# A change to a kernel

A Trainium2 kernel in Tile for eight cores. Each change is traced through the code before it is run; then its result is given, and at the end why.

## The inputs

From the reference program:

~~~python
kernel_name = 'mk_seq_preln_d1_jaxref_r8_a76617'
~~~

The reference program's inputs, by name, type and shape, before any split over the cores:

~~~text
L0_attn_x: bfloat16 [8, 512, 128]
L0_attn_Wq: bfloat16 [128, 128]
L0_attn_bq: bfloat16 [128]
L0_attn_Wk: bfloat16 [128, 128]
L0_attn_bk: bfloat16 [128]
L0_attn_Wv: bfloat16 [128, 128]
L0_attn_bv: bfloat16 [128]
L0_attn_Wo: bfloat16 [128, 128]
L0_attn_bo: bfloat16 [128]
L0_attn_head_mask: bfloat16 [16]
L0_ffn_Wfc_s: bfloat16 [128, 512]
L0_ffn_bfc_s: bfloat16 [512]
L0_ffn_Wproj_s: bfloat16 [512, 128]
L0_ffn_bproj_s: bfloat16 [128]
L0_ffn_Wr: bfloat16 [128, 8]
L0_ffn_Wfc: bfloat16 [8, 128, 512]
L0_ffn_bfc: bfloat16 [8, 512]
L0_ffn_Wproj: bfloat16 [8, 512, 128]
L0_ffn_bproj: bfloat16 [8, 128]
~~~

## The kernel

This version passes the check below.

~~~python
import concourse.bass as bass
import concourse.tile as tile
from concourse import mybir
import numpy as np
import ml_dtypes
from concourse.masks import make_identity
_N_CORES = 8
F32 = mybir.dt.float32
BF16 = mybir.dt.bfloat16
I32 = mybir.dt.int32
U32 = mybir.dt.uint32
ALU = mybir.AluOpType
ACT = mybir.ActivationFunctionType
PSUM = bass.MemoryType.PSUM
H, D, C = 16, 8, 128
T = 512
NT = 4
E = 8
NE = E + 1
HID = 512
EPS = 1e-5
SCALE = 1.0 / (8.0 ** 0.5)
SHIFT = 64.0 / SCALE
(O_ID, O_INDK, O_INDQ, O_BLK, O_PERM, O_GM, O_KM, O_QC, O_KC) = (
    0, 128, 256, 768, 896, 1024, 1028, 1032, 1033)
N_CONST = 1034
def _constants():
    p = np.arange(128)
    a = np.zeros((128, N_CONST), np.float32)
    a[p, O_ID + p] = 1.0
    h, d = p // 8, p % 8
    g, j = h // 4, h % 4
    a[p, O_INDK + 32 * j + g] = 1.0
    a[p, O_INDQ + 128 * g + 32 * j + 8] = -0.5
    r = p % 32
    a[p[r < 4], O_BLK + (p - r + 8)[r < 4]] = 1.0
    a[p, O_PERM + 32 * j + d] = 1.0
    for k in range(4):
        a[g == k, O_GM + k] = 1.0
        a[r == k, O_KM + k] = -0.5
    a[r == 8, O_QC] = SHIFT
    a[r == 8, O_KC] = 1.0
    return a.astype(ml_dtypes.bfloat16)
def input_shard_spec():
    return {"L0_attn_x": (("core_a", "core_b", "hbm"), None, None)}
def kernel(tc, ins, outs):
    nc = tc.nc
    out = outs[0][:, :, :]
    ins = {k: v[tuple(slice(None) for _ in v.shape)] for k, v in ins.items()}
    x = ins["L0_attn_x"]
    Wfc, Wproj = ins["L0_ffn_Wfc"], ins["L0_ffn_Wproj"]
    consts_t = nc.inline_tensor(_constants(), name="consts_t")
    consts = consts_t[:, :]
    with (
        tc.tile_pool(name="const", bufs=1) as cst,
        tc.tile_pool(name="work", bufs=1) as wk,
        tc.tile_pool(name="ptile", bufs=6) as pp,
        tc.tile_pool(name="htile", bufs=4) as hp,
        tc.tile_pool(name="small", bufs=2) as sm,
        tc.tile_pool(name="psS", bufs=3, space=PSUM) as psS,
        tc.tile_pool(name="psA", bufs=2, space=PSUM) as psA,
    ):
        x_sb = cst.tile([128, NT, C], BF16, name="x_sb")
        nc.sync.dma_start(out=x_sb[:], in_=x[0].rearrange("(p n) c -> p n c", n=NT))
        cb = cst.tile([128, N_CONST], BF16, name="cb")
        nc.scalar.dma_start(out=cb[:], in_=consts)
        wnat = cst.tile([128, 4, C], BF16, name="wnat")
        for i, nm in enumerate(("Wq", "Wk", "Wv", "Wo")):
            eng = nc.scalar if i < 2 else nc.sync
            eng.dma_start(out=wnat[:, i, :], in_=ins["L0_attn_" + nm][:, :])
        bqk = cst.tile([128, 2], BF16, name="bqk")
        nc.gpsimd.dma_start(out=bqk[:, 0:1], in_=ins["L0_attn_bq"].rearrange("(p o) -> p o", o=1))
        nc.gpsimd.dma_start(out=bqk[:, 1:2], in_=ins["L0_attn_bk"].rearrange("(p o) -> p o", o=1))
        bv_b = cst.tile([128, C], BF16, name="bv_b")
        nc.sync.dma_start(out=bv_b[:], in_=ins["L0_attn_bv"].partition_broadcast(128))
        bo_b = cst.tile([128, C], BF16, name="bo_b")
        nc.sync.dma_start(out=bo_b[:], in_=ins["L0_attn_bo"].partition_broadcast(128))
        hm = cst.tile([128, H], BF16, name="hm")
        nc.sync.dma_start(out=hm[:], in_=ins["L0_attn_head_mask"].partition_broadcast(128))
        wfc = cst.tile([128, NE, HID], BF16, name="wfc")
        w0b = cst.tile([128, NE, HID], BF16, name="w0b")
        wpj = cst.tile([128, NE, 4, C], BF16, name="wpj")
        wr = cst.tile([128, E], BF16, name="wr")
        wr0 = cst.tile([128, E], BF16, name="wr0")
        bpj = cst.tile([NE, C], BF16, name="bpj")
        nc.sync.dma_start(out=wfc[:, 0, :], in_=ins["L0_ffn_Wfc_s"][:, :])
        nc.sync.dma_start(out=wfc[:, 1:NE, :], in_=Wfc.rearrange("e c h -> c e h"))
        nc.sync.dma_start(out=w0b[:, 0, :], in_=ins["L0_ffn_Wfc_s"][0, :].partition_broadcast(128))
        nc.sync.dma_start(out=w0b[:, 1:NE, :], in_=Wfc[:, 0, :].partition_broadcast(128))
        nc.sync.dma_start(out=wr[:], in_=ins["L0_ffn_Wr"][:, :])
        nc.sync.dma_start(out=wr0[:], in_=ins["L0_ffn_Wr"][0, :].partition_broadcast(128))
        nc.sync.dma_start(out=bpj[0:E, :], in_=ins["L0_ffn_bproj"][:, :])
        nc.sync.dma_start(out=bpj[E:NE, :], in_=ins["L0_ffn_bproj_s"].rearrange("(o c) -> o c", o=1))
        nc.sync.dma_start(
            out=wpj[:, 0, :, :], in_=ins["L0_ffn_Wproj_s"].rearrange("(p j) c -> p j c", j=4)
        )
        nc.sync.dma_start(
            out=wpj[:, 1:NE, :, :], in_=Wproj.rearrange("e (p j) c -> p e j c", j=4)
        )
        ident = cb[:, O_ID : O_ID + 128]
        pidx = cst.tile([128, 1], I32, name="pidx")
        nc.gpsimd.iota(pidx[:], [[0, 1]], base=0, channel_multiplier=1)
        eio = cst.tile([128, E], F32, name="eio")
        nc.gpsimd.iota(eio[:], [[1, E]], base=0, channel_multiplier=0, allow_small_or_imprecise_dtypes=True)
        v_aug = cst.tile([128, NT, H, 10], BF16, name="v_aug")
        nc.gpsimd.memset(v_aug[:, :, :, 8:10], 1.0)
        cfq = cst.tile([128, 2], F32, name="cfq")
        nc.vector.tensor_copy(cfq[:], cb[:, O_QC : O_QC + 2])
        wpad = cst.tile([128, 2, H, 32], BF16, name="wpad")
        nc.gpsimd.memset(wpad[:], 0.0)
        bqkf = cst.tile([128, 2], F32, name="bqkf")
        nc.vector.tensor_copy(bqkf[:], bqk[:])
        bmask = cst.tile([128, 2, 4], BF16, name="bmask")
        for i in range(2):
            nc.vector.tensor_scalar(
                bmask[:, i, :], cb[:, O_GM : O_GM + 4], bqkf[:, i : i + 1], None, ALU.mult
            )
        wT = cst.tile([128, 4, C], BF16, name="wT")
        pw = psA.tile([128, 4, C], BF16, name="pw", tag="aux")
        for i in range(4):
            nc.tensor.transpose(pw[:, i, :], wnat[:, i, :], ident)
        nc.vector.tensor_copy(wT[:], pw[:])
        nc.vector.tensor_copy(
            wpad[:, :, :, 0:8], wT[:, 0:2, :].rearrange("c w (h d) -> c w h d", d=D)
        )
        xh = wk.tile([128, NT, C], BF16, name="xh")
        st = sm.tile([128, NT, 6], F32, name="st")
        mv = sm.tile([128, NT, 2], F32, name="mv")
        for n in range(NT):
            nc.vector.bn_stats(st[:, n, :], x_sb[:, n, :])
            nc.vector.bn_aggr(mv[:, n, :], st[:, n, :])
        epsc = cst.tile([128, 1], F32, name="epsc")
        nc.vector.memset(epsc[:], EPS)
        lnv = sm.tile([128, NT], F32, name="lnv")
        rstd = sm.tile([128, NT], F32, name="rstd")
        nc.scalar.activation(lnv[:], mv[:, :, 1], ACT.Ln, bias=epsc[:], scale=1.0)
        nc.scalar.activation(rstd[:], lnv[:], ACT.Exp, scale=-0.5)
        for n in range(NT):
            nc.vector.tensor_scalar(
                xh[:, n, :], x_sb[:, n, :], mv[:, n, 0:1], rstd[:, n : n + 1], ALU.subtract, ALU.mult
            )
        px = psA.tile([128, NT, C], BF16, name="px", tag="aux")
        for n in range(NT):
            nc.tensor.transpose(px[:, n, :], xh[:, n, :], ident)
        xT = wk.tile([128, T], BF16, name="xT")
        nc.vector.tensor_copy(xT[:], px[:].rearrange("p n c -> p (n c)"))
        qk = psS.tile([128, 2, T], F32, name="qk", tag="S")
        nc.tensor.matmul(qk[:, 1, :], lhsT=wT[:, 1, :], rhs=xT[:], start=True, stop=True)
        nc.tensor.matmul(qk[:, 0, :], lhsT=wT[:, 0, :], rhs=xT[:], start=True, stop=True)
        sq = wk.tile([128, 2, T], BF16, name="sq")
        nc.scalar.activation(sq[:, 1, :], qk[:, 1, :], ACT.Square, bias=bqkf[:, 1:2], scale=1.0)
        nc.scalar.activation(sq[:, 0, :], qk[:, 0, :], ACT.Square, bias=bqkf[:, 0:1], scale=1.0)
        kn = psS.tile([128, T], F32, name="kn", tag="S")
        nc.tensor.matmul(kn[:], lhsT=cb[:, O_INDK : O_INDK + 128], rhs=sq[:, 1, :], start=True, stop=True)
        pb0 = psA.tile([128, 2, 4], F32, name="pb0", tag="aux")
        perm = cb[:, O_PERM : O_PERM + 128]
        nc.tensor.matmul(pb0[:], lhsT=perm, rhs=bmask[:], start=True, stop=True)
        bias0 = wk.tile([128, 2, 4], F32, name="bias0")
        nc.vector.tensor_scalar(bias0[:, 0, :], pb0[:, 0, :], cfq[:, 0:1], None, ALU.add)
        nc.vector.tensor_scalar(bias0[:, 1, :], pb0[:, 1, :], cfq[:, 1:2], None, ALU.add)
        km = sm.tile([128, 1], F32, name="km")
        nc.vector.tensor_reduce(km[:], kn[:], mybir.AxisListType.X, ALU.max)
        kmm = sm.tile([128, 4], BF16, name="kmm")
        nc.vector.tensor_scalar(kmm[:], cb[:, O_KM : O_KM + 4], km[:], None, ALU.mult)
        pb1 = psA.tile([128, 4], F32, name="pb1", tag="aux")
        nc.tensor.matmul(pb1[:], lhsT=cb[:, O_BLK : O_BLK + 128], rhs=kmm[:], start=True, stop=True)
        biasq = wk.tile([128, 4], F32, name="biasq")
        nc.vector.tensor_tensor(biasq[:], pb1[:], bias0[:, 0, :], ALU.add)
        qT = wk.tile([128, 4, T], BF16, name="qT")
        kT = wk.tile([128, 4, T], BF16, name="kT")
        def qkgroup(g):
            pool, tag = (psS, "S") if g == 0 else (psA, "aux")
            pk = pool.tile([128, T], F32, name="pk", tag=tag)
            lw = wpad[:, 1, 4 * g : 4 * g + 4, :].rearrange("c h d -> c (h d)")
            nc.tensor.matmul(pk[:], lhsT=lw, rhs=xT[:], start=True, stop=True)
            if g == 0:
                nc.scalar.activation(kT[:, g, :], pk[:], ACT.Identity, bias=bias0[:, 1, g : g + 1], scale=1.0)
            else:
                nc.vector.tensor_scalar(kT[:, g, :], pk[:], bias0[:, 1, g : g + 1], None, ALU.add)
            pq = pool.tile([128, T], F32, name="pq", tag=tag)
            lw = wpad[:, 0, 4 * g : 4 * g + 4, :].rearrange("c h d -> c (h d)")
            nc.tensor.matmul(pq[:], lhsT=lw, rhs=xT[:], start=True, stop=False)
            nc.tensor.matmul(
                pq[:], lhsT=cb[:, O_INDQ + 128 * g : O_INDQ + 128 * (g + 1)], rhs=sq[:, 0, :],
                start=False, stop=True,
            )
            nc.vector.tensor_scalar(qT[:, g, :], pq[:], biasq[:, g : g + 1], None, ALU.add)
        qkgroup(0)
        pv = psS.tile([128, NT, C], F32, name="pv", tag="S")
        for n in range(NT):
            nc.tensor.matmul(
                pv[:, n, :], lhsT=xT[:, n * 128 : (n + 1) * 128], rhs=wT[:, 2, :], start=True, stop=True
            )
        for n in range(NT):
            nc.vector.tensor_tensor(
                v_aug[:, n, :, 0:8],
                pv[:, n, :].rearrange("p (h d) -> p h d", d=D),
                bv_b[:].rearrange("p (h d) -> p h d", d=D),
                ALU.add,
            )
        for g in range(1, 4):
            qkgroup(g)
        xb = wk.tile([128, NT, C], F32, name="xb")
        for n in range(NT):
            nc.gpsimd.tensor_tensor(xb[:, n, :], x_sb[:, n, :], bo_b[:], ALU.add)
        nc.vector.tensor_tensor(wfc[:], wfc[:], w0b[:], ALU.subtract)
        nc.vector.tensor_tensor(wr[:], wr[:], wr0[:], ALU.subtract)
        nc.sync.dma_start(out=wfc[0:1, 0, :], in_=ins["L0_ffn_bfc_s"].rearrange("(o h) -> o h", o=1))
        nc.sync.dma_start(out=wfc[0:1, 1:NE, :], in_=ins["L0_ffn_bfc"].rearrange("(o e) h -> o e h", o=1))
        mine = [wk.tile([128, 2, C], BF16, name=f"mine{hf}") for hf in range(2)]
        every = [wk.tile([128, 8, 2 * C], BF16, name=f"every{hf}") for hf in range(2)]
        state = [dict() for _ in range(2)]
        def attention(hf):
            q0 = hf * 256
            o = psA.tile([128, 2, H, 9], F32, name=f"o{hf}", tag="aux")
            first = True
            for m in range(4):
                for jp in range(2):
                    for kp in range(2):
                        s = psS.tile([128, 4, 256], F32, name="s", tag="S")
                        for b in range(2):
                            j = 2 * jp + b
                            for k2 in range(2):
                                kt = 2 * kp + k2
                                nc.tensor.matmul(
                                    s[:, 2 * b + k2, :],
                                    lhsT=kT[32 * j : 32 * j + 32, m, kt * 128 : (kt + 1) * 128],
                                    rhs=qT[32 * j : 32 * j + 32, m, q0 : q0 + 256],
                                    start=True,
                                    stop=True,
                                )
                        p = pp.tile([128, 4, 256], BF16, name="p", tag="p")
                        nc.scalar.activation(p[:], s[:], ACT.Exp, scale=SCALE)
                        for b in range(2):
                            h = 4 * m + 2 * jp + b
                            for k2 in range(2):
                                kt = 2 * kp + k2
                                for qt in range(2):
                                    last = m == 3 and jp == 1 and kp == 1 and b == 1 and k2 == 1 and qt == 1
                                    nc.tensor.matmul(
                                        o[:, qt, h, :],
                                        lhsT=p[:, 2 * b + k2, qt * 128 : (qt + 1) * 128],
                                        rhs=v_aug[:, kt, h, 0:9],
                                        start=first,
                                        stop=last,
                                        skip_group_check=True,
                                    )
                                    first = False
            state[hf]["o"] = o
        def post(hf):
            o = state[hf]["o"]
            rz = sm.tile([128, 2, H], F32, name="rz")
            nc.vector.reciprocal(rz[:], o[:, :, :, 8])
            on = sm.tile([128, 2, H, D], BF16, name="on")
            for qt in range(2):
                nc.vector.tensor_tensor(
                    on[:, qt],
                    o[:, qt, :, 0:8],
                    rz[:, qt, :].unsqueeze(2).to_broadcast([128, H, D]),
                    ALU.mult,
                )
            po = psA.tile([128, 2, C], BF16, name="po", tag="aux")
            for qt in range(2):
                nc.tensor.transpose(po[:, qt, :], on[:, qt].rearrange("p h d -> p (h d)"), ident)
            oT = sm.tile([128, 2, C], BF16, name="oT")
            nc.vector.tensor_copy(oT[:], po[:])
            pa = psA.tile([128, 2, C], F32, name="pa", tag="aux")
            for qt in range(2):
                nc.tensor.matmul(pa[:, qt, :], lhsT=oT[:, qt, :], rhs=woT[:], start=True, stop=True)
            acc = wk.tile([128, 2, C], F32, name=f"acc{hf}")
            nc.vector.tensor_tensor(acc[:], pa[:], xb[:, 2 * hf : 2 * hf + 2, :], ALU.add)
            st2 = sm.tile([128, 2, 6], F32, name="st2")
            mv2 = sm.tile([128, 2, 2], F32, name="mv2")
            for qt in range(2):
                nc.vector.bn_stats(st2[:, qt, :], acc[:, qt, :])
                nc.vector.bn_aggr(mv2[:, qt, :], st2[:, qt, :])
            ve = sm.tile([128, 2], F32, name="ve")
            nc.vector.tensor_scalar(ve[:], mv2[:, :, 1], EPS, None, ALU.add)
            vh = sm.tile([128, 2], F32, name="vh")
            nc.vector.tensor_scalar(vh[:], ve[:], -0.5, None, ALU.mult)
            y = sm.tile([128, 2], F32, name="y")
            nc.vector.tensor_scalar(
                y[:].bitcast(I32), ve[:].bitcast(I32), -0.5, float(0x5F3759DF), ALU.mult, ALU.add
            )
            t = sm.tile([128, 2], F32, name="t")
            for _ in range(3):
                nc.vector.tensor_tensor(t[:], y[:], y[:], ALU.mult)
                nc.vector.tensor_tensor(t[:], t[:], vh[:], ALU.mult)
                nc.vector.scalar_tensor_tensor(y[:], t[:], 1.5, y[:], ALU.add, ALU.mult)
            x2 = sm.tile([128, 2, C], BF16, name="x2")
            for qt in range(2):
                nc.vector.tensor_scalar(
                    x2[:, qt, :], acc[:, qt, :], mv2[:, qt, 0:1], y[:, qt : qt + 1], ALU.subtract, ALU.mult
                )
            nc.vector.memset(x2[:, :, 0:1], 1.0)
            p2 = psA.tile([128, 2, C], BF16, name="p2", tag="aux")
            for qt in range(2):
                nc.tensor.transpose(p2[:, qt, :], x2[:, qt, :], ident)
            x2T = wk.tile([128, 256], BF16, name=f"x2T{hf}")
            nc.vector.tensor_copy(x2T[:], p2[:].rearrange("p a c -> p (a c)"))
            state[hf].update(acc=acc, x2T=x2T)
        def router(hf):
            x2T = state[hf]["x2T"]
            pl = psA.tile([128, 2, E], F32, name="pl", tag="aux")
            for qt in range(2):
                nc.tensor.matmul(
                    pl[:, qt, :], lhsT=x2T[:, qt * 128 : (qt + 1) * 128], rhs=wr[:], start=True, stop=True
                )
            lg = sm.tile([128, 2, E], F32, name="lg")
            nc.vector.tensor_copy(lg[:], pl[:])
            mx = sm.tile([128, 2, 8], F32, name="mx")
            ix = sm.tile([128, 2, 8], U32, name="ix")
            for qt in range(2):
                nc.vector.max(mx[:, qt, :], lg[:, qt, :])
                nc.vector.max_index(ix[:, qt, :], mx[:, qt, :], lg[:, qt, :])
            ixf = sm.tile([128, 2, 2], F32, name="ixf")
            nc.vector.tensor_copy(ixf[:], ix[:, :, 0:2])
            df = sm.tile([128, 2], F32, name="df")
            nc.vector.tensor_tensor(df[:], mx[:, :, 0], mx[:, :, 1], ALU.subtract)
            th = sm.tile([128, 2], F32, name="th")
            nc.scalar.activation(th[:], df[:], ACT.Tanh, scale=0.5)
            w12 = sm.tile([128, 2, 2], F32, name="w12")
            nc.vector.tensor_scalar(w12[:, 0, :], th[:], 0.5, 0.5, ALU.mult, ALU.add)
            nc.vector.tensor_scalar(w12[:, 1, :], th[:], -0.5, 0.5, ALU.mult, ALU.add)
            ga = sm.tile([128, 2, E], F32, name="ga")
            gb = sm.tile([128, 2, E], F32, name="gb")
            for qt in range(2):
                nc.vector.tensor_scalar(
                    ga[:, qt, :], eio[:], ixf[:, qt, 0:1], w12[:, 0, qt : qt + 1], ALU.is_equal, ALU.mult
                )
                nc.vector.tensor_scalar(
                    gb[:, qt, :], eio[:], ixf[:, qt, 1:2], w12[:, 1, qt : qt + 1], ALU.is_equal, ALU.mult
                )
            gate = wk.tile([128, 2, E], F32, name=f"gate{hf}")
            nc.vector.tensor_tensor(gate[:], ga[:], gb[:], ALU.add)
            gbf = sm.tile([128, 2, NE], BF16, name="gbf")
            nc.vector.memset(gbf[:], 1.0)
            nc.vector.tensor_copy(gbf[:, :, 0:E], gate[:])
            pg = psA.tile([NE, 2, C], BF16, name="pg", tag="aux")
            for qt in range(2):
                nc.tensor.transpose(pg[:, qt, :], gbf[:, qt, :], ident)
            gT = wk.tile([NE, 2, C], BF16, name=f"gT{hf}")
            nc.vector.tensor_copy(gT[:], pg[:])
            state[hf].update(gate=gate, gT=gT)
        def fc(hf, e):
            x2T = state[hf]["x2T"]
            f = psS.tile([128, 4, 256], F32, name="f", tag="S")
            wv = wfc[:, e, :].rearrange("c (p j) -> c j p", j=4)
            for j in range(4):
                nc.tensor.matmul(f[:, j, :], lhsT=wv[:, j, :], rhs=x2T[:], start=True, stop=True)
            h = hp.tile([128, 4, 256], BF16, name="h", tag="h")
            nc.scalar.activation(h[:], f[:], ACT.Gelu_apprx_tanh)
            return h
        def proj(hf, e, h):
            pr = psA.tile([128, 2, C], F32, name="pr", tag="aux")
            for qt in range(2):
                for j in range(4):
                    nc.tensor.matmul(
                        pr[:, qt, :],
                        lhsT=h[:, j, qt * 128 : (qt + 1) * 128],
                        rhs=wpj[:, e, j, :],
                        start=(j == 0),
                        stop=(j == 3),
                    )
            acc, gate = state[hf]["acc"], state[hf].get("gate")
            if e == 0:
                nc.vector.tensor_tensor(acc[:], pr[:], acc[:], ALU.add)
            else:
                dst = mine[hf] if e == NE - 1 else acc
                for qt in range(2):
                    nc.vector.scalar_tensor_tensor(
                        dst[:, qt, :], pr[:, qt, :], gate[:, qt, e - 1 : e], acc[:, qt, :], ALU.mult, ALU.add
                    )
        def bias(hf):
            pb = psA.tile([128, 2, C], F32, name="pb", tag="aux")
            gT = state[hf]["gT"]
            for qt in range(2):
                nc.tensor.matmul(pb[:, qt, :], lhsT=gT[:, qt, :], rhs=bpj[:], start=True, stop=True)
            acc = state[hf]["acc"]
            nc.vector.tensor_tensor(acc[:], pb[:], acc[:], ALU.add)
        def moe(hf):
            for e in range(NE):
                h = fc(hf, e)
                if e == 0:
                    router(hf)
                proj(hf, e, h)
                if e == 1:
                    bias(hf)
        hmx = cst.tile([128, 1], F32, name="hmx")
        hsel = cst.tile([128, H], F32, name="hsel")
        hio = cst.tile([128, H], F32, name="hio")
        nc.gpsimd.iota(hio[:], [[1, H]], base=0, channel_multiplier=0, allow_small_or_imprecise_dtypes=True)
        ph = cst.tile([128, 1], I32, name="ph")
        nc.vector.tensor_scalar(ph[:], pidx[:], 3, None, ALU.logical_shift_right)
        phf = cst.tile([128, 1], F32, name="phf")
        nc.vector.tensor_copy(phf[:], ph[:])
        nc.vector.scalar_tensor_tensor(
            hsel[:], hio[:], phf[:], hm[:], ALU.is_equal, ALU.mult, accum_out=hmx[:]
        )
        woT = cst.tile([128, C], BF16, name="woT")
        nc.vector.tensor_scalar(woT[:], wT[:, 3, :], hmx[:], None, ALU.mult)
        attention(0)
        attention(1)
        post(0)
        post(1)
        moe(0)
        moe(1)
        with tc.collective(
            replica_groups=[list(range(8))], shared_outs=[e[:] for e in every], sems=2
        ) as cc:
            for hf in range(2):
                cc.remote_dma_broadcast_einops(
                    every[hf][:],
                    mine[hf][:].rearrange("p n c -> p (n c)"),
                    remote_sem=cc.sems[hf],
                    repeat="R p f -> S p R f",
                )
            for hf in range(2):
                cc.wait_inc(cc.sems[hf], 16, acquire=[every[hf][:]])
        ov = out.rearrange("r (p a n) c -> a p r (n c)", a=2, n=2)
        for hf in range(2):
            nc.sync.dma_start(out=ov[hf], in_=every[hf][:])
~~~

## The check

Each version is built for the chip and then run in the instruction-level simulator with its race detector on. The run must end, and the outputs must be finite and agree with the reference within bounds. A version can fail by a data race, a semaphore race, a deadlock, NaN or inf, wrong values, a read of memory that it has not written, or a refusal by the build. The simulator fills memory that was never written with NaN and refuses most reads of bytes that still belong to an earlier tile. Tile gives a tile its slot at its first write; tiles of one tag take their slots in the order in which the code first writes them, while other ready work may be reordered; a deadlock over slots is found when the kernel is built.

## Change 1, to the kernel above

~~~diff
--- before.py
+++ after.py
@@ -20,26 +20,26 @@
 HID = 512
 EPS = 1e-5
 SCALE = 1.0 / (8.0 ** 0.5)
-SHIFT = 64.0 / SCALE
-(O_ID, O_INDK, O_INDQ, O_BLK, O_PERM, O_GM, O_KM, O_QC, O_KC) = (
-    0, 128, 256, 768, 896, 1024, 1028, 1032, 1033)
-N_CONST = 1034
+SHIFT = 72.0 / SCALE
+(O_INDK, O_INDQ, O_PERM, O_GM, O_BC, O_SEL, O_HS, O_EIO) = (0, 512, 1024, 1152, 1156, 1164, 1168, 1184)
+N_CONST = 1192
 def _constants():
     p = np.arange(128)
     a = np.zeros((128, N_CONST), np.float32)
-    a[p, O_ID + p] = 1.0
     h, d = p // 8, p % 8
     g, j = h // 4, h % 4
-    a[p, O_INDK + 32 * j + g] = 1.0
-    a[p, O_INDQ + 128 * g + 32 * j + 8] = -0.5
     r = p % 32
-    a[p[r < 4], O_BLK + (p - r + 8)[r < 4]] = 1.0
+    a[p, O_INDK + 128 * g + 32 * j + 8] = -0.5
+    a[p, O_INDQ + 128 * g + 32 * j + 9] = -0.5
     a[p, O_PERM + 32 * j + d] = 1.0
     for k in range(4):
         a[g == k, O_GM + k] = 1.0
-        a[r == k, O_KM + k] = -0.5
-    a[r == 8, O_QC] = SHIFT
-    a[r == 8, O_KC] = 1.0
+        a[p == 32 * k + 8, O_SEL + k] = -1.0
+    a[r == 8, O_BC : O_BC + 4] = 1.0
+    a[r == 9, O_BC : O_BC + 4] = SHIFT
+    a[r == 9, O_BC + 4 : O_BC + 8] = 1.0
+    a[p, O_HS + h] = 1.0
+    a[:, O_EIO : O_EIO + 8] = np.arange(8)
     return a.astype(ml_dtypes.bfloat16)
 def input_shard_spec():
     return {"L0_attn_x": (("core_a", "core_b", "hbm"), None, None)}
@@ -60,19 +60,27 @@
         tc.tile_pool(name="psS", bufs=3, space=PSUM) as psS,
         tc.tile_pool(name="psA", bufs=2, space=PSUM) as psA,
     ):
+        zero = cst.tile([128, T], BF16, name="zero")
+        nc.vector.memset(zero[:], 0.0)
+        mhalf = cst.tile([128, NT], F32, name="mhalf")
+        nc.vector.memset(mhalf[:], -0.5)
+        identt = cst.tile([128, 128], BF16, name="ident")
+        make_identity(nc, identt[:])
+        ident = identt[:]
         x_sb = cst.tile([128, NT, C], BF16, name="x_sb")
         nc.sync.dma_start(out=x_sb[:], in_=x[0].rearrange("(p n) c -> p n c", n=NT))
+        wnat = cst.tile([128, 4, C], BF16, name="wnat")
+        nc.scalar.dma_start(out=wnat[:, 1, :], in_=ins["L0_attn_Wk"][:, :])
+        nc.sync.dma_start(out=wnat[:, 0, :], in_=ins["L0_attn_Wq"][:, :])
         cb = cst.tile([128, N_CONST], BF16, name="cb")
+        bqk = cst.tile([128, 2], BF16, name="bqk")
+        nc.scalar.dma_start(out=bqk[:, 1:2], in_=ins["L0_attn_bk"].rearrange("(p o) -> p o", o=1))
+        nc.sync.dma_start(out=bqk[:, 0:1], in_=ins["L0_attn_bq"].rearrange("(p o) -> p o", o=1))
         nc.scalar.dma_start(out=cb[:], in_=consts)
-        wnat = cst.tile([128, 4, C], BF16, name="wnat")
-        for i, nm in enumerate(("Wq", "Wk", "Wv", "Wo")):
-            eng = nc.scalar if i < 2 else nc.sync
-            eng.dma_start(out=wnat[:, i, :], in_=ins["L0_attn_" + nm][:, :])
-        bqk = cst.tile([128, 2], BF16, name="bqk")
-        nc.gpsimd.dma_start(out=bqk[:, 0:1], in_=ins["L0_attn_bq"].rearrange("(p o) -> p o", o=1))
-        nc.gpsimd.dma_start(out=bqk[:, 1:2], in_=ins["L0_attn_bk"].rearrange("(p o) -> p o", o=1))
+        nc.sync.dma_start(out=wnat[:, 2, :], in_=ins["L0_attn_Wv"][:, :])
         bv_b = cst.tile([128, C], BF16, name="bv_b")
         nc.sync.dma_start(out=bv_b[:], in_=ins["L0_attn_bv"].partition_broadcast(128))
+        nc.sync.dma_start(out=wnat[:, 3, :], in_=ins["L0_attn_Wo"][:, :])
         bo_b = cst.tile([128, C], BF16, name="bo_b")
         nc.sync.dma_start(out=bo_b[:], in_=ins["L0_attn_bo"].partition_broadcast(128))
         hm = cst.tile([128, H], BF16, name="hm")
@@ -83,138 +91,184 @@
         wr = cst.tile([128, E], BF16, name="wr")
         wr0 = cst.tile([128, E], BF16, name="wr0")
         bpj = cst.tile([NE, C], BF16, name="bpj")
+        nc.sync.dma_start(out=wr[:], in_=ins["L0_ffn_Wr"][:, :])
+        nc.sync.dma_start(out=wr0[:], in_=ins["L0_ffn_Wr"][0, :].partition_broadcast(128))
+        nc.sync.dma_start(out=bpj[0:E, :], in_=ins["L0_ffn_bproj"][:, :])
+        nc.sync.dma_start(out=bpj[E:NE, :], in_=ins["L0_ffn_bproj_s"].rearrange("(o c) -> o c", o=1))
         nc.sync.dma_start(out=wfc[:, 0, :], in_=ins["L0_ffn_Wfc_s"][:, :])
         nc.sync.dma_start(out=wfc[:, 1:NE, :], in_=Wfc.rearrange("e c h -> c e h"))
         nc.sync.dma_start(out=w0b[:, 0, :], in_=ins["L0_ffn_Wfc_s"][0, :].partition_broadcast(128))
         nc.sync.dma_start(out=w0b[:, 1:NE, :], in_=Wfc[:, 0, :].partition_broadcast(128))
-        nc.sync.dma_start(out=wr[:], in_=ins["L0_ffn_Wr"][:, :])
-        nc.sync.dma_start(out=wr0[:], in_=ins["L0_ffn_Wr"][0, :].partition_broadcast(128))
-        nc.sync.dma_start(out=bpj[0:E, :], in_=ins["L0_ffn_bproj"][:, :])
-        nc.sync.dma_start(out=bpj[E:NE, :], in_=ins["L0_ffn_bproj_s"].rearrange("(o c) -> o c", o=1))
         nc.sync.dma_start(
             out=wpj[:, 0, :, :], in_=ins["L0_ffn_Wproj_s"].rearrange("(p j) c -> p j c", j=4)
         )
         nc.sync.dma_start(
             out=wpj[:, 1:NE, :, :], in_=Wproj.rearrange("e (p j) c -> p e j c", j=4)
         )
-        ident = cb[:, O_ID : O_ID + 128]
-        pidx = cst.tile([128, 1], I32, name="pidx")
-        nc.gpsimd.iota(pidx[:], [[0, 1]], base=0, channel_multiplier=1)
-        eio = cst.tile([128, E], F32, name="eio")
-        nc.gpsimd.iota(eio[:], [[1, E]], base=0, channel_multiplier=0, allow_small_or_imprecise_dtypes=True)
-        v_aug = cst.tile([128, NT, H, 10], BF16, name="v_aug")
-        nc.gpsimd.memset(v_aug[:, :, :, 8:10], 1.0)
-        cfq = cst.tile([128, 2], F32, name="cfq")
-        nc.vector.tensor_copy(cfq[:], cb[:, O_QC : O_QC + 2])
         wpad = cst.tile([128, 2, H, 32], BF16, name="wpad")
-        nc.gpsimd.memset(wpad[:], 0.0)
+        nc.gpsimd.memset(wpad[:, 1], 0.0)
+        nc.gpsimd.memset(wpad[:, 0], 0.0)
+        ones = cst.tile([128, 128], BF16, name="ones")
+        nc.gpsimd.memset(ones[:], 1.0)
+        warm = psS.tile([128, 2, T], F32, name="warm", tag="S")
+        for i in range(8):
+            nc.tensor.matmul(warm[:, 0, :], lhsT=zero[:, 0:128], rhs=zero[:], start=True, stop=True)
+        xh = wk.tile([128, NT, C], BF16, name="xh")
+        xT = wk.tile([128, T], BF16, name="xT")
+        wT = cst.tile([128, 4, C], BF16, name="wT")
         bqkf = cst.tile([128, 2], F32, name="bqkf")
-        nc.vector.tensor_copy(bqkf[:], bqk[:])
         bmask = cst.tile([128, 2, 4], BF16, name="bmask")
+        bias0 = wk.tile([128, 2, 4], F32, name="bias0")
+        def layernorm(dst, src, n, tagn):
+            st = sm.tile([128, n, 6], F32, name="st" + tagn)
+            mv = sm.tile([128, n, 2], F32, name="mv" + tagn)
+            for i in range(n):
+                nc.vector.bn_stats(st[:, i, :], src[:, i, :])
+                nc.vector.bn_aggr(mv[:, i, :], st[:, i, :])
+            rstd = sm.tile([128, n], F32, name="rstd" + tagn)
+            nc.gpsimd.tensor_scalar(rstd[:], mv[:, :, 1], EPS, None, ALU.add)
+            nc.gpsimd.tensor_tensor(rstd[:], rstd[:], mhalf[:, 0:n], ALU.pow)
+            for i in range(n):
+                nc.vector.tensor_scalar(
+                    dst[:, i, :], src[:, i, :], mv[:, i, 0:1], rstd[:, i : i + 1], ALU.subtract, ALU.mult
+                )
+        def wtrans(idx):
+            pw = psA.tile([128, len(idx), C], BF16, name="pw", tag="aux")
+            for k, i in enumerate(idx):
+                nc.tensor.transpose(pw[:, k, :], wnat[:, i, :], ident)
+            return pw
+        def xtrans(hf):
+            px = psA.tile([128, 2, C], BF16, name="px", tag="aux")
+            for k in range(2):
+                nc.tensor.transpose(px[:, k, :], xh[:, 2 * hf + k, :], ident)
+            nc.vector.tensor_copy(xT[:, 256 * hf : 256 * hf + 256], px[:].rearrange("p n c -> p (n c)"))
+        layernorm(xh[:, 0:2, :], x_sb[:, 0:2, :], 2, "a")
+        pw = wtrans((0, 1))
+        nc.scalar.activation(wT[:, 0:2, :], pw[:], ACT.Copy)
+        nc.scalar.activation(wpad[:, 1, :, 0:8], pw[:, 1, :].rearrange("c (h d) -> c h d", d=D), ACT.Copy)
+        nc.scalar.activation(wpad[:, 0, :, 0:8], pw[:, 0, :].rearrange("c (h d) -> c h d", d=D), ACT.Copy)
+        nc.gpsimd.tensor_copy(bqkf[:], bqk[:])
+        xtrans(0)
+        layernorm(xh[:, 2:4, :], x_sb[:, 2:4, :], 2, "b")
         for i in range(2):
-            nc.vector.tensor_scalar(
+            nc.gpsimd.tensor_scalar(
                 bmask[:, i, :], cb[:, O_GM : O_GM + 4], bqkf[:, i : i + 1], None, ALU.mult
             )
-        wT = cst.tile([128, 4, C], BF16, name="wT")
-        pw = psA.tile([128, 4, C], BF16, name="pw", tag="aux")
-        for i in range(4):
-            nc.tensor.transpose(pw[:, i, :], wnat[:, i, :], ident)
-        nc.vector.tensor_copy(wT[:], pw[:])
-        nc.vector.tensor_copy(
-            wpad[:, :, :, 0:8], wT[:, 0:2, :].rearrange("c w (h d) -> c w h d", d=D)
+        pb0 = psA.tile([128, 8], F32, name="pb0", tag="aux")
+        nc.tensor.matmul(
+            pb0[:], lhsT=cb[:, O_PERM : O_PERM + 128], rhs=bmask[:].rearrange("p a b -> p (a b)"),
+            start=True, stop=True,
         )
-        xh = wk.tile([128, NT, C], BF16, name="xh")
-        st = sm.tile([128, NT, 6], F32, name="st")
-        mv = sm.tile([128, NT, 2], F32, name="mv")
-        for n in range(NT):
-            nc.vector.bn_stats(st[:, n, :], x_sb[:, n, :])
-            nc.vector.bn_aggr(mv[:, n, :], st[:, n, :])
-        epsc = cst.tile([128, 1], F32, name="epsc")
-        nc.vector.memset(epsc[:], EPS)
-        lnv = sm.tile([128, NT], F32, name="lnv")
-        rstd = sm.tile([128, NT], F32, name="rstd")
-        nc.scalar.activation(lnv[:], mv[:, :, 1], ACT.Ln, bias=epsc[:], scale=1.0)
-        nc.scalar.activation(rstd[:], lnv[:], ACT.Exp, scale=-0.5)
-        for n in range(NT):
-            nc.vector.tensor_scalar(
-                xh[:, n, :], x_sb[:, n, :], mv[:, n, 0:1], rstd[:, n : n + 1], ALU.subtract, ALU.mult
-            )
-        px = psA.tile([128, NT, C], BF16, name="px", tag="aux")
-        for n in range(NT):
-            nc.tensor.transpose(px[:, n, :], xh[:, n, :], ident)
-        xT = wk.tile([128, T], BF16, name="xT")
-        nc.vector.tensor_copy(xT[:], px[:].rearrange("p n c -> p (n c)"))
-        qk = psS.tile([128, 2, T], F32, name="qk", tag="S")
-        nc.tensor.matmul(qk[:, 1, :], lhsT=wT[:, 1, :], rhs=xT[:], start=True, stop=True)
-        nc.tensor.matmul(qk[:, 0, :], lhsT=wT[:, 0, :], rhs=xT[:], start=True, stop=True)
-        sq = wk.tile([128, 2, T], BF16, name="sq")
-        nc.scalar.activation(sq[:, 1, :], qk[:, 1, :], ACT.Square, bias=bqkf[:, 1:2], scale=1.0)
-        nc.scalar.activation(sq[:, 0, :], qk[:, 0, :], ACT.Square, bias=bqkf[:, 0:1], scale=1.0)
-        kn = psS.tile([128, T], F32, name="kn", tag="S")
-        nc.tensor.matmul(kn[:], lhsT=cb[:, O_INDK : O_INDK + 128], rhs=sq[:, 1, :], start=True, stop=True)
-        pb0 = psA.tile([128, 2, 4], F32, name="pb0", tag="aux")
-        perm = cb[:, O_PERM : O_PERM + 128]
-        nc.tensor.matmul(pb0[:], lhsT=perm, rhs=bmask[:], start=True, stop=True)
-        bias0 = wk.tile([128, 2, 4], F32, name="bias0")
-        nc.vector.tensor_scalar(bias0[:, 0, :], pb0[:, 0, :], cfq[:, 0:1], None, ALU.add)
-        nc.vector.tensor_scalar(bias0[:, 1, :], pb0[:, 1, :], cfq[:, 1:2], None, ALU.add)
-        km = sm.tile([128, 1], F32, name="km")
-        nc.vector.tensor_reduce(km[:], kn[:], mybir.AxisListType.X, ALU.max)
-        kmm = sm.tile([128, 4], BF16, name="kmm")
-        nc.vector.tensor_scalar(kmm[:], cb[:, O_KM : O_KM + 4], km[:], None, ALU.mult)
-        pb1 = psA.tile([128, 4], F32, name="pb1", tag="aux")
-        nc.tensor.matmul(pb1[:], lhsT=cb[:, O_BLK : O_BLK + 128], rhs=kmm[:], start=True, stop=True)
-        biasq = wk.tile([128, 4], F32, name="biasq")
-        nc.vector.tensor_tensor(biasq[:], pb1[:], bias0[:, 0, :], ALU.add)
+        nc.vector.tensor_tensor(
+            bias0[:].rearrange("p a b -> p (a b)"), pb0[:], cb[:, O_BC : O_BC + 8], ALU.add
+        )
         qT = wk.tile([128, 4, T], BF16, name="qT")
         kT = wk.tile([128, 4, T], BF16, name="kT")
+        sq = wk.tile([128, 2, T], BF16, name="sq")
+        qk = psS.tile([128, 2, T], F32, name="qk", tag="S")
+        pkq0 = psS.tile([128, 2, T], F32, name="pkq0", tag="S")
+        def proj_in(dst, w, hf, first, last):
+            cols = slice(256 * hf, 256 * hf + 256)
+            nc.tensor.matmul(dst[:, w, cols], lhsT=wT[:, w, :], rhs=xT[:, cols], start=first, stop=last,
+                             skip_group_check=True)
+        def padded(dst, w, g, cols, first):
+            lw = wpad[:, w, 4 * g : 4 * g + 4, :].rearrange("c h d -> c (h d)")
+            nc.tensor.matmul(dst, lhsT=lw, rhs=xT[:, cols], start=first, stop=False, skip_group_check=True)
+        def aug(dst, w, g, cols, last):
+            o_ = (O_INDQ, O_INDK)[w] + 128 * g
+            nc.tensor.matmul(dst, lhsT=cb[:, o_ : o_ + 128], rhs=sq[:, w, cols], start=False, stop=last,
+                             skip_group_check=True)
+        def evac(w, g, cols, src, eng):
+            dst = (qT, kT)[w][:, g, cols]
+            b = bias0[:, w, g : g + 1]
+            if eng is nc.scalar:
+                nc.scalar.activation(dst, src, ACT.Identity, bias=b, scale=1.0)
+            else:
+                eng.tensor_scalar(dst, src, b, None, ALU.add)
+        for hf in range(2):
+            cols = slice(256 * hf, 256 * hf + 256)
+            if hf == 1:
+                xtrans(1)
+            for w in (1, 0):
+                proj_in(qk, w, hf, hf == 0, hf == 1)
+                nc.scalar.activation(
+                    sq[:, w, cols], qk[:, w, cols], ACT.Square, bias=bqkf[:, w : w + 1], scale=1.0
+                )
+            for w in (1, 0):
+                padded(pkq0[:, w, cols], w, 0, cols, hf == 0)
+            for w in (1, 0):
+                aug(pkq0[:, w, cols], w, 0, cols, hf == 1)
+                evac(w, 0, cols, pkq0[:, w, cols], nc.vector)
+        full = slice(0, T)
         def qkgroup(g):
-            pool, tag = (psS, "S") if g == 0 else (psA, "aux")
-            pk = pool.tile([128, T], F32, name="pk", tag=tag)
-            lw = wpad[:, 1, 4 * g : 4 * g + 4, :].rearrange("c h d -> c (h d)")
-            nc.tensor.matmul(pk[:], lhsT=lw, rhs=xT[:], start=True, stop=True)
-            if g == 0:
-                nc.scalar.activation(kT[:, g, :], pk[:], ACT.Identity, bias=bias0[:, 1, g : g + 1], scale=1.0)
-            else:
-                nc.vector.tensor_scalar(kT[:, g, :], pk[:], bias0[:, 1, g : g + 1], None, ALU.add)
-            pq = pool.tile([128, T], F32, name="pq", tag=tag)
-            lw = wpad[:, 0, 4 * g : 4 * g + 4, :].rearrange("c h d -> c (h d)")
-            nc.tensor.matmul(pq[:], lhsT=lw, rhs=xT[:], start=True, stop=False)
-            nc.tensor.matmul(
-                pq[:], lhsT=cb[:, O_INDQ + 128 * g : O_INDQ + 128 * (g + 1)], rhs=sq[:, 0, :],
-                start=False, stop=True,
+            for w in (1, 0):
+                pk = psA.tile([128, T], F32, name="pk", tag="aux")
+                padded(pk[:], w, g, full, True)
+                aug(pk[:], w, g, full, True)
+                evac(w, g, full, pk[:], nc.vector)
+        v_aug = cst.tile([128, NT, H, 10], BF16, name="v_aug")
+        v_sb = wk.tile([128, NT, C], BF16, name="v_sb")
+        kmin = wk.tile([128, 4], F32, name="kmin")
+        kms = wk.tile([128, 4, 4], BF16, name="kms")
+        wkey = wk.tile([128, 4, NT, 4], F32, name="wkey")
+        sel = cb[:, O_SEL : O_SEL + 4]
+        def values():
+            pw2 = wtrans((2, 3))
+            nc.vector.tensor_copy(wT[:, 2:4, :], pw2[:])
+            pv = psA.tile([128, NT, C], F32, name="pv", tag="aux")
+            for n in range(NT):
+                nc.tensor.matmul(
+                    pv[:, n, :], lhsT=xT[:, n * 128 : (n + 1) * 128], rhs=wT[:, 2, :], start=True, stop=True
+                )
+            nc.vector.tensor_tensor(
+                v_sb[:], pv[:], bv_b[:].unsqueeze(1).to_broadcast([128, NT, C]), ALU.add
             )
-            nc.vector.tensor_scalar(qT[:, g, :], pq[:], biasq[:, g : g + 1], None, ALU.add)
-        qkgroup(0)
-        pv = psS.tile([128, NT, C], F32, name="pv", tag="S")
-        for n in range(NT):
-            nc.tensor.matmul(
-                pv[:, n, :], lhsT=xT[:, n * 128 : (n + 1) * 128], rhs=wT[:, 2, :], start=True, stop=True
-            )
-        for n in range(NT):
-            nc.vector.tensor_tensor(
-                v_aug[:, n, :, 0:8],
-                pv[:, n, :].rearrange("p (h d) -> p h d", d=D),
-                bv_b[:].rearrange("p (h d) -> p h d", d=D),
-                ALU.add,
-            )
-        for g in range(1, 4):
-            qkgroup(g)
+        def weights(gs):
+            n = len(gs)
+            pkw = psA.tile([128, n, NT, 4], F32, name="pkw", tag="aux")
+            for i, g in enumerate(gs):
+                nc.vector.tensor_reduce(kmin[:, g : g + 1], kT[:, g, :], mybir.AxisListType.X, ALU.min)
+                nc.vector.tensor_scalar(kms[:, g, :], sel, kmin[:, g : g + 1], -1.0, ALU.mult, ALU.mult)
+                nc.tensor.matmul(
+                    pkw[:, i], lhsT=ones[:], rhs=kms[:, g, :].unsqueeze(1).to_broadcast([128, NT, 4]),
+                    start=(i == 0), stop=False, skip_group_check=True,
+                )
+                for kt in range(NT):
+                    nc.tensor.matmul(
+                        pkw[:, i, kt, :], lhsT=kT[:, g, kt * 128 : (kt + 1) * 128], rhs=sel,
+                        start=False, stop=(i == n - 1 and kt == NT - 1), skip_group_check=True,
+                    )
+            g0 = gs[0]
+            nc.scalar.activation(wkey[:, g0 : g0 + n], pkw[:], ACT.Exp, scale=SCALE)
+            for g in gs:
+                nc.vector.tensor_tensor(
+                    v_aug[:, :, 4 * g : 4 * g + 4, 0:8],
+                    v_sb[:, :, 32 * g : 32 * g + 32].rearrange("p n (h d) -> p n h d", d=D),
+                    wkey[:, g].unsqueeze(3).to_broadcast([128, NT, 4, D]),
+                    ALU.mult,
+                )
+                nc.vector.tensor_copy(v_aug[:, :, 4 * g : 4 * g + 4, 8], wkey[:, g])
         xb = wk.tile([128, NT, C], F32, name="xb")
         for n in range(NT):
             nc.gpsimd.tensor_tensor(xb[:, n, :], x_sb[:, n, :], bo_b[:], ALU.add)
-        nc.vector.tensor_tensor(wfc[:], wfc[:], w0b[:], ALU.subtract)
-        nc.vector.tensor_tensor(wr[:], wr[:], wr0[:], ALU.subtract)
-        nc.sync.dma_start(out=wfc[0:1, 0, :], in_=ins["L0_ffn_bfc_s"].rearrange("(o h) -> o h", o=1))
-        nc.sync.dma_start(out=wfc[0:1, 1:NE, :], in_=ins["L0_ffn_bfc"].rearrange("(o e) h -> o e h", o=1))
+        def fold():
+            nc.vector.tensor_tensor(wr[:], wr[:], wr0[:], ALU.subtract)
+            for e in range(NE):
+                nc.vector.tensor_tensor(wfc[:, e, :], wfc[:, e, :], w0b[:, e, :], ALU.subtract)
+            nc.sync.dma_start(out=wfc[0:1, 0, :], in_=ins["L0_ffn_bfc_s"].rearrange("(o h) -> o h", o=1))
+            nc.sync.dma_start(
+                out=wfc[0:1, 1:NE, :], in_=ins["L0_ffn_bfc"].rearrange("(o e) h -> o e h", o=1)
+            )
         mine = [wk.tile([128, 2, C], BF16, name=f"mine{hf}") for hf in range(2)]
         every = [wk.tile([128, 8, 2 * C], BF16, name=f"every{hf}") for hf in range(2)]
         state = [dict() for _ in range(2)]
-        def attention(hf):
+        def attention(hf, m0, m1):
             q0 = hf * 256
-            o = psA.tile([128, 2, H, 9], F32, name=f"o{hf}", tag="aux")
-            first = True
-            for m in range(4):
+            if m0 == 0:
+                state[hf]["o"] = psA.tile([128, 2, H, 9], F32, name=f"o{hf}", tag="aux")
+            o = state[hf]["o"]
+            first = m0 == 0
+            for m in range(m0, m1):
                 for jp in range(2):
                     for kp in range(2):
                         s = psS.tile([128, 4, 256], F32, name="s", tag="S")
@@ -246,7 +300,6 @@
                                         skip_group_check=True,
                                     )
                                     first = False
-            state[hf]["o"] = o
         def post(hf):
             o = state[hf]["o"]
             rz = sm.tile([128, 2, H], F32, name="rz")
@@ -269,29 +322,8 @@
                 nc.tensor.matmul(pa[:, qt, :], lhsT=oT[:, qt, :], rhs=woT[:], start=True, stop=True)
             acc = wk.tile([128, 2, C], F32, name=f"acc{hf}")
             nc.vector.tensor_tensor(acc[:], pa[:], xb[:, 2 * hf : 2 * hf + 2, :], ALU.add)
-            st2 = sm.tile([128, 2, 6], F32, name="st2")
-            mv2 = sm.tile([128, 2, 2], F32, name="mv2")
-            for qt in range(2):
-                nc.vector.bn_stats(st2[:, qt, :], acc[:, qt, :])
-                nc.vector.bn_aggr(mv2[:, qt, :], st2[:, qt, :])
-            ve = sm.tile([128, 2], F32, name="ve")
-            nc.vector.tensor_scalar(ve[:], mv2[:, :, 1], EPS, None, ALU.add)
-            vh = sm.tile([128, 2], F32, name="vh")
-            nc.vector.tensor_scalar(vh[:], ve[:], -0.5, None, ALU.mult)
-            y = sm.tile([128, 2], F32, name="y")
-            nc.vector.tensor_scalar(
-                y[:].bitcast(I32), ve[:].bitcast(I32), -0.5, float(0x5F3759DF), ALU.mult, ALU.add
-            )
-            t = sm.tile([128, 2], F32, name="t")
-            for _ in range(3):
-                nc.vector.tensor_tensor(t[:], y[:], y[:], ALU.mult)
-                nc.vector.tensor_tensor(t[:], t[:], vh[:], ALU.mult)
-                nc.vector.scalar_tensor_tensor(y[:], t[:], 1.5, y[:], ALU.add, ALU.mult)
             x2 = sm.tile([128, 2, C], BF16, name="x2")
-            for qt in range(2):
-                nc.vector.tensor_scalar(
-                    x2[:, qt, :], acc[:, qt, :], mv2[:, qt, 0:1], y[:, qt : qt + 1], ALU.subtract, ALU.mult
-                )
+            layernorm(x2, acc, 2, "c")
             nc.vector.memset(x2[:, :, 0:1], 1.0)
             p2 = psA.tile([128, 2, C], BF16, name="p2", tag="aux")
             for qt in range(2):
@@ -326,10 +358,10 @@
             gb = sm.tile([128, 2, E], F32, name="gb")
             for qt in range(2):
                 nc.vector.tensor_scalar(
-                    ga[:, qt, :], eio[:], ixf[:, qt, 0:1], w12[:, 0, qt : qt + 1], ALU.is_equal, ALU.mult
+                    ga[:, qt, :], cb[:, O_EIO : O_EIO + E], ixf[:, qt, 0:1], w12[:, 0, qt : qt + 1], ALU.is_equal, ALU.mult
                 )
                 nc.vector.tensor_scalar(
-                    gb[:, qt, :], eio[:], ixf[:, qt, 1:2], w12[:, 1, qt : qt + 1], ALU.is_equal, ALU.mult
+                    gb[:, qt, :], cb[:, O_EIO : O_EIO + E], ixf[:, qt, 1:2], w12[:, 1, qt : qt + 1], ALU.is_equal, ALU.mult
                 )
             gate = wk.tile([128, 2, E], F32, name=f"gate{hf}")
             nc.vector.tensor_tensor(gate[:], ga[:], gb[:], ALU.add)
@@ -381,28 +413,30 @@
         def moe(hf):
             for e in range(NE):
                 h = fc(hf, e)
-                if e == 0:
-                    router(hf)
                 proj(hf, e, h)
                 if e == 1:
                     bias(hf)
+        woT = cst.tile([128, C], BF16, name="woT")
         hmx = cst.tile([128, 1], F32, name="hmx")
         hsel = cst.tile([128, H], F32, name="hsel")
-        hio = cst.tile([128, H], F32, name="hio")
-        nc.gpsimd.iota(hio[:], [[1, H]], base=0, channel_multiplier=0, allow_small_or_imprecise_dtypes=True)
-        ph = cst.tile([128, 1], I32, name="ph")
-        nc.vector.tensor_scalar(ph[:], pidx[:], 3, None, ALU.logical_shift_right)
-        phf = cst.tile([128, 1], F32, name="phf")
-        nc.vector.tensor_copy(phf[:], ph[:])
+        attention(0, 0, 1)
+        values()
+        weights((0,))
+        for g in range(1, 4):
+            qkgroup(g)
+        weights((1, 2, 3))
+        attention(0, 1, 4)
         nc.vector.scalar_tensor_tensor(
-            hsel[:], hio[:], phf[:], hm[:], ALU.is_equal, ALU.mult, accum_out=hmx[:]
+            hsel[:], hm[:], 1.0, cb[:, O_HS : O_HS + H], ALU.mult, ALU.mult, accum_out=hmx[:]
         )
-        woT = cst.tile([128, C], BF16, name="woT")
         nc.vector.tensor_scalar(woT[:], wT[:, 3, :], hmx[:], None, ALU.mult)
-        attention(0)
-        attention(1)
+        fold()
+        attention(1, 0, 1)
         post(0)
+        router(0)
+        attention(1, 1, 4)
         post(1)
+        router(1)
         moe(0)
         moe(1)
         with tc.collective(
~~~

### Trace

1. The hunks in order.
 - Constants: `O_ID`, `O_BLK`, `O_KM`, `O_QC` and `O_KC` go; `O_BC`, `O_SEL`, `O_HS` and `O_EIO` come; `N_CONST` is 1192 and `SHIFT` is 72/SCALE.
 - Loads: `zero`, `mhalf` and `ident` become tiles; DMAs are reordered over the scalar and sync queues.
 - Prologue: `wpad` is cleared in halves; `ones` and eight `warm` matmuls (tag "S") appear; the iotas and the `v_aug` memset go.
 - Norm: `layernorm` uses gpsimd `pow`; `xtrans` works by halves.
 - q/k: `qk` and `pkq0` (tag "S") take half-width groups; `pk` and `pb0` use tag "aux".
 - Values: `values()` and `weights()` write `v_sb`, `wkey` and `v_aug`.
 - `fold()` holds the `wfc` subtraction and its DMAs.
 - `attention(hf, m0, m1)` runs in pieces; `post` uses `layernorm`; `router` reads `O_EIO`; the call order at the end changes.

2. Constants. Offsets run 0, 512, 1024, 1152, 1156, 1164, 1168, 1184, and 1184+8 = 1192, so no column is shared. `O_BC` is 8 wide, `O_SEL` 4, `O_HS` 16 = H. `a[p, O_HS + h]` puts the head one-hot at h = p//8, which replaces `hio`/`phf`. For rows: q row 8 is 1, q row 9 is SHIFT − 0.5q², k row 8 is −0.5k², k row 9 is 1. The score is q·k − 0.5k² − 0.5q² + SHIFT, at most SHIFT. After `scale=SCALE` the exponent is at most about 72, and exp(72) is near 2e31, finite in bf16 and fp32. The range holds.

3. Who writes `ident` and `mhalf`? `make_identity(nc, identt[:])` and the memset precede all transposes and pows. `bqkf` is copied from both columns of `bqk`, both loaded by DMA. `mhalf[:, 0:n]` with n = 2 is within NT = 4. gpsimd reads `mv`, `rstd` and `cb`, all SBUF; the Trainium skill's PSUM page forbids GpSimd only PSUM operands. These close.

4. PSUM space. `warm`, `qk`, `pkq0`, `s` and `f` are 128×1024 fp32 = 4 KiB, two banks; three slots make six. `psA` has two slots of one bank; `pk` and `pv` are 2 KiB and `pkw` at n = 3 is 192 bytes. The total is 8 banks, exactly full.

5. Does the half-width accumulation lose sums? `proj_in` for hf = 0 has `start=True` on columns 0:256 of bank w; for hf = 1 it has `start=False` on 256:512. The skill's PSUM page says `first_mm` clears the bank's bits without touching data, and a later matmul overwrites where the bit is clear. Columns 256:512 are therefore overwritten. In `pkq0` w = 1 and w = 0 lie in different banks; `padded` starts, `aug` adds to the same columns. The hf = 1 pass writes only columns 256:512, so the first half stays intact until read.

6. `pkw` by hand for gs = (1, 2, 3). i = 0: the `ones` matmul with `start=True` clears the bank and writes columns 0:16; four kt matmuls add 4 columns each. i = 1: `start=False` on columns 16:32, bits clear, overwritten, then added to. i = 2 the same at 32:48. The value is kmin + 0.5k², which is at most about 0, so `wkey` is at most about 1. Shapes `[128, NT, 4]` agree with `wkey[:, g]`. The sums are sound.

7. Slots of "aux" late in the code. `o0` holds one slot while `pw2`, `pv`, `pkw` and `pk` use the other; each is evacuated by code that does not need a third slot. `pkw` of `weights((1,2,3))` needs `kT`, produced earlier by `qkgroup`. `o1` is first written in `attention(1, 0, 1)` while `o0` waits for `post(0)`: two held, two slots. `post(0)` reads `o0` into `rz` and `on` before `po` is written, which frees a slot. `po`, `pa`, `p2`, `pl` and `pg` then take it in turn. No cycle is seen.

8. `fold()` subtracts `w0b` per expert, then the two DMAs rewrite row 0 of `wfc`; `fold()` is called before `moe` in the code. `woT` is written before `post(0)`. `gate` and `gT` come from `router` before `moe`. These reads find their writer.

9. Who writes `v_aug` before its first read? The old code had `nc.gpsimd.memset(v_aug[:, :, :, 8:10], 1.0)` and the eight value columns before any attention. Both are removed. The only remaining writers are in `weights`: `v_aug[:, :, 4 * g : 4 * g + 4, 0:8]` and `v_aug[:, :, 4 * g : 4 * g + 4, 8]`.
 The call order is `attention(0, 0, 1)`, `values()`, `weights((0,))`, then qkgroups, `weights((1, 2, 3))`, `attention(0, 1, 4)`.

10. Is the consuming matmul deferred out of `attention(0, 0, 1)`? First trip: m = 0, jp = 0, kp = 0 writes `s`, exponentiates into `p`, then for b = 0, k2 = 0, qt = 0 issues the matmul into `o[:, 0, 0, :]` with `rhs=v_aug[:, kt, h, 0:9]`, kt = 0, h = 0. Middle trip: jp = 1, kp = 0, b = 0 reads h = 2. Last trip: jp = 1, kp = 1, b = 1, k2 = 1 reads `v_aug[:, 3, 3, 0:9]`. All 32 such matmuls are traced inside the loop, with no deferral.

11. Could dependency tracking turn this round? Dependencies follow the traced order. The read of heads 0 to 3 is traced before the write by `weights((0,))`, so the edge recorded is a write after a read: the writer waits for the matmuls, not the reverse. Reordering of ready work cannot place the write first. `v_aug` also gets its slot at its first write, and that write has not been traced. Columns 0:9 of heads 0 to 3 are therefore read before any write, on every schedule.

12. Weighing. Constants, banks, accumulation, slots and the other moved reads close. The read in step 10 is certain and independent of schedule. Its NaN would reach `o`, but the unwritten read is met before any output. Whether the build notices or the simulator does cannot be read here; either way the cause is a read with no earlier writer. The forecast is a failure by reading unwritten memory.

Verdict before the run: it reads memory that it has not written, or goes out of bounds (chance of passing: 4 in 100).

### Result

The version read memory that it had not written, or went out of bounds.

~~~text
concourse.bass_interp.WorkerFailure: Worker process crashed during simulation: 1 (exit code 1), 2 (exit code 1), 3 (exit code 1), 4 (exit code 1), 5 (exit code 1), 6 (exit code 1), 7 (exit code 1), 8 (exit code 1)
Worker 1 raised RuntimeError: Attempt to read data for sbuf tensor v_aug_245 (id: 39) accessed memory that's uninitialized
(The other workers' errors are in this exception's `raised`, and on stderr.)
~~~

## Trying a fix

Steps 9 to 11 found this: `v_aug_245` in worker 1's message is the tile that `attention(0, 0, 1)` reads before `weights((0,))` is traced. A repair can put `values()` and `weights((0,))` first; groups 1 to 3 may stay behind that attention piece.

~~~diff
--- before.py
+++ after.py
@@ -420,7 +420,7 @@
         hmx = cst.tile([128, 1], F32, name="hmx")
         hsel = cst.tile([128, H], F32, name="hsel")
-        attention(0, 0, 1)
         values()
         weights((0,))
+        attention(0, 0, 1)
         for g in range(1, 4):
             qkgroup(g)
~~~

`values()` fills `v_sb`, and `weights((0,))` fills columns 0 to 8 of heads 0 to 3 before their readers; heads 4 to 15 follow before `attention(0, 1, 4)`. `pw2`, `pv` and the first `pkw` pass through "aux" before `o0`, so the slots still suffice. `wkey` cancels the key norm kept in row 8 of `kT`. The remaining risk is numerical bounds, or a later fault that the NaN read hid. Chance of passing: 88 in 100.

The patched version passed the check.

The run confirms that the new call order passes the check; a chip was not run. The patch cures the fault, since both writers now precede the first read. It gives up the part of the change that put group 0's score products and exponentials ahead of the value work in traced order; groups 1 to 3 stay behind that piece. The two calls could also stand directly after the definition of `weights`.

## Why change 1 failed

The rule comes from the check's statement, that a read of unwritten memory fails, and from the code's call order: Tile takes dependencies from traced order, so a write traced after a read can only wait for it. Before the change, the memset of the ones columns and the four value additions all stood ahead of `attention(0)`.

A chip was not run. There the matmuls of heads 0 to 3 for the first query half would use whatever those bytes of SBUF held, since the write waits for the read, so that part of the attention output could not be relied on.

The trace in hindsight. The forecast was right, and steps 9 to 11 decided it. Recounted: 2·2·2·2·2 = 32 matmuls that read `v_aug` in the first piece; constants end at 1192; six plus two banks make eight; `pkw` is 3·4·4·4 = 192 bytes. The result settles the doubt of step 12: the build accepted the kernel, and the simulator raised the error. The patched version passed, so no second fault stood behind the first in this check.

To carry over. When a change moves a read ahead of code that fills its operand, or drops an early write of that operand, list the remaining writers and check that every byte the read takes is written by one that precedes it in traced order. Writers of other bytes may come later, as `weights((1, 2, 3))` does after `attention(0, 0, 1)` in the patched version.
